# A change to a kernel

A Trainium2 kernel in raw Bass. Each change is traced through the code before it is run; then its result is given, and at the end why.

## The inputs

The reference program's inputs, by name, type and shape:

~~~text
L0_attn_hidden_states: float32 [8, 512, 128]
L0_attn_Wq: float32 [128, 128]
L0_attn_Wk: float32 [128, 128]
L0_attn_Wv: float32 [128, 128]
L0_attn_Wo: float32 [128, 128]
L0_ffn_gate_w: float32 [8, 128]
L0_ffn_expert_bias: float32 [8]
L0_ffn_w_up: float32 [8, 176, 128]
L0_ffn_w_down: float32 [8, 128, 176]
L0_ffn_shared_w_up: float32 [176, 128]
L0_ffn_shared_w_down: float32 [128, 176]
~~~

## The kernel

This version passes the check below. Parts that the changes do not touch are left out, as marked.

~~~python
from contextlib import ExitStack
import numpy as np
import concourse.bass as bass
from concourse import mybir
F32 = mybir.dt.float32
BF16 = mybir.dt.bfloat16
U32 = mybir.dt.uint32
ALU = mybir.AluOpType
ACT = mybir.ActivationFunctionType
AX = mybir.AxisListType
P = 128
BATCH, SEQ, DIM = 8, 512, 128
HEADS = 16
HEAD = DIM // HEADS
CHUNKS = SEQ // P
GROUP = 4
GROUPS = HEADS // GROUP
EXPERTS, HID = 8, 176
TAIL = HID - P
TAIL_ROWS = 64
PAIRS = EXPERTS // 2
EPS = 1e-5
PARTS = 3
Q_PART = [0, 1, 2, 0, 1, 0]
K_PART = [0, 0, 0, 1, 1, 2]
SCORE_ROWS = HEAD * len(Q_PART)
HALF_ROWS = 64
LEAD = 6
VCOLS = 32
ROW_BYTES_SEM = 16
SLOT_DMAS = 2 * len(Q_PART)
SCALE = float(HEAD) ** 0.5
(UT1, OT, Y, X1T, GATE, SH_MAIN, SH_TAIL, XE0, XE1, XE2, UP0, UP1, UPT0, XE3, UP2, UP3, UPT1,
 UP4, UP5, UPT2, UP6, UP7, UPT3, DOWN) = range(24)
POST_USES = 25
XE_USE = [XE0, XE1, XE2, XE3]
UP_USE = [(UP0, UP1, UPT0), (UP2, UP3, UPT1), (UP4, UP5, UPT2), (UP6, UP7, UPT3)]
AUX_FIRST, AUX_USES = 6, 9
AUX_PROJ = [0, 1, 3, 4, 5]
AUX_NEGMAX = {1: 2, 2: 6, 3: 7}
def build_layer(nc, x, x_t, rope, consts, w_qkv, w_o, gate_w, bias, up_main, up_tail, down_main, down_tail,
                sh_up, sh_down, out):
    with ExitStack() as ctx:
        def sb(name, shape, dt=F32):
            return ctx.enter_context(nc.sbuf_tensor(name, shape, dt))
        def psum(name, shape, dt=F32):
            return ctx.enter_context(nc.psum_tensor(name, shape, dt))
        def sem(name):
            return ctx.enter_context(nc.semaphore(name))
        exp_ps = psum("exp_ps", [P, 2, SEQ])
        max_ps = psum("max_ps", [P, 2, SEQ])
        pv_ps = psum("pv_ps", [P, SEQ])
        aux_ps = psum("aux_ps", [P, SEQ])
        post_ps = psum("post_ps", [P, 2, SEQ])
# ... lines 55 to 85 left out
        x1t = sb("x1t", [P, SEQ])
# ... lines 87 to 103 left out
        upt_f = stage[:, 1024:1024 + EXPERTS * TAIL_ROWS].rearrange("p (e n) -> p e n", e=EXPERTS)
        dnm_f = stage[:, 1536:1536 + EXPERTS * DIM].rearrange("p (e n) -> p e n", e=EXPERTS)
        dnt_f = stage[:, 2560:2560 + PAIRS * DIM].rearrange("p (e n) -> p e n", e=PAIRS)
        sh_relu = sb("sh_relu", [P, 2, SEQ])
        sh_hid = sh_relu
        wqkv_sb = sb("wqkv_sb", [P, 5, DIM])
        wo_sb = sb("wo_sb", [P, DIM])
        gate_sb = sb("gate_sb", [P, EXPERTS])
        upm = sb("upm", [P, EXPERTS, P], BF16)
        upt = sb("upt", [P, EXPERTS, TAIL_ROWS], BF16)
        dnm = sb("dnm", [P, EXPERTS, DIM], BF16)
        dnt = sb("dnt", [P, PAIRS, DIM], BF16)
        shup_sb = sb("shup_sb", [P, HID])
        shdn_sb = sb("shdn_sb", [P, 2, DIM])
        qkv_w_loaded = sem("qkv_w_loaded")
        post_w_loaded = sem("post_w_loaded")
        weights_cast = sem("weights_cast")
        ones_set = sem("ones_set")
        ident_cast = sem("ident_cast")
        xt_loaded = sem("xt_loaded")
        xtok_loaded = sem("xtok_loaded")
        proj_filled = sem("proj_filled")
        negrow_filled = sem("negrow_filled")
# ... lines 127 to 143 left out
        post_filled = sem("post_filled")
# ... lines 145 to 154 left out
        sh_ready = sem("sh_ready")
        stored = sem("stored")
        ROUTE_STEPS = 7
        def at_least(eng, s, value):
            if isinstance(value, int) and value <= 0:
                return
            eng.wait_ge(s, value)
        def aux_proj(b, first, k):
            return k if first else AUX_USES * b + (AUX_FIRST - AUX_USES + AUX_PROJ[k])
        def aux_negmax(b, g, last):
            if g == 0:
                return AUX_USES * b + (AUX_FIRST - 1)
            return AUX_USES * b + (AUX_FIRST + (g - 1 if last else AUX_NEGMAX[g]))
        def post_full(c, n):
            return POST_USES * c + (n + 2)
        def wait_post_bank(eng, c, n):
            at_least(eng, post_drained[n % 2], (13 * c + (n // 2 + 1)) if n % 2 == 0 else (12 * c + n // 2))
        def wait_post_drained(eng, c, n):
            eng.wait_ge(post_drained[n % 2], (13 * c + (n // 2 + 2)) if n % 2 == 0 else (12 * c + (n // 2 + 1)))
        part_dram = nc.dram_tensor("part_dram", (2, 2, PARTS, P, SEQ), BF16, kind="Internal").ap()
# ... lines 175 to 179 left out
        def _(sp):
            def load_xt(b, first):
                if not first:
                    sp.wait_ge(proj_filled, 5 * b)
                sp.dma_start(xt[:, :], xt_v[b]).then_inc(xt_loaded, 16)
            def load_xtok(c):
                at_least(sp, stats_done[0], 4 * c)
                sp.dma_start(xtok[:, :, :], x_v[c]).then_inc(xtok_loaded, 16)
            def store_part(b, par, which, n):
                sp.wait_ge((part0_done, part1_done, part2_done)[n], 2 * b + which + 1)
                sp.dma_start(part_dram[par, which, n], part[:, which, n, :]).then_inc(part_stored[which][n], 16)
            def place_part(b, par, which, n):
                op = (q_op, k_op)[which]
                sp.wait_ge(part_stored[which][n], 16 * b + 16)
                src = part_dram[par, which, n].rearrange("(a c d) s -> c d a s", c=2, d=HEAD)
                for slot, part_of in enumerate((Q_PART, K_PART)[which]):
                    if part_of != n:
                        continue
                    for hp in range(2):
                        row = HALF_ROWS * hp + HEAD * slot
                        sp.dma_start(op[row:row + HEAD, par, :, :], src[hp]).then_inc((q_placed, k_placed)[which], 16)
            def place_q_k(b, par, first):
                if not first:
                    at_least(sp, exp_filled, 64 * (b - 1))
                    at_least(sp, max_filled, 64 * (b - 1))
                store_part(b, par, 0, 0)
                store_part(b, par, 0, 1)
                place_part(b, par, 0, 0)
                store_part(b, par, 0, 2)
                place_part(b, par, 0, 1)
                store_part(b, par, 1, 0)
                place_part(b, par, 0, 2)
                store_part(b, par, 1, 1)
                place_part(b, par, 1, 0)
                place_part(b, par, 1, 1)
                store_part(b, par, 1, 2)
                place_part(b, par, 1, 2)
            def place_negmax(b, par, g, last=False):
                sp.wait_ge(aux_drained, aux_negmax(b, g, last) + 1)
                for hp in range(2):
                    for a in range(2):
                        src = PARTS * (2 * hp + a)
                        row = HALF_ROWS * hp + SCORE_ROWS
                        sp.dma_start(q_op[row:row + PARTS, par, 2 * g + a, :], negrow[src:src + PARTS, g % 2, :])\
                          .then_inc(negmax_placed[g % 2], 16)
            def iteration(b, par, first, last):
                if not last:
                    load_xt(b + 1, False)
                if not first:
                    load_xtok(b - 1)
                place_negmax(b, par, 1, last)
                if not last:
                    place_q_k(b + 1, 1 - par, False)
                place_negmax(b, par, 2, last)
                place_negmax(b, par, 3, last)
                if not last:
                    place_negmax(b + 1, 1 - par, 0)
            load_xt(0, True)
            sp.dma_start(wqkv_sb[:, :, :], w_qkv.rearrange("j d o -> d j o")).then_inc(qkv_w_loaded, 16)
            sp.dma_start(cos_sin[:, :, :], rope.rearrange("j d s -> d j s")).then_inc(qkv_w_loaded, 16)
            sp.dma_start(ident[:, :], consts[:, 0:P]).then_inc(qkv_w_loaded, 16)
            sp.dma_start(eid[:, :, :], consts[:, P:P + CHUNKS * EXPERTS].rearrange("p (c e) -> p c e", c=CHUNKS))\
              .then_inc(qkv_w_loaded, 16)
            sp.wait_ge(ones_set, 5)
            place_q_k(0, 0, True)
            place_negmax(0, 0, 0)
            for dst, src in ((wo_sb[:, :], w_o), (gate_sb[:, :], gate_w), (bias_sb[:, :, :], bias),
                             (upm_f[:, :, :], up_main), (upt_f[:, :, :], up_tail), (dnm_f[:, :, :], down_main),
                             (dnt_f[0:TAIL, :, :], down_tail[:, 0]),
                             (dnt_f[TAIL_ROWS:TAIL_ROWS + TAIL, :, :], down_tail[:, 1]),
                             (shup_sb[:, :], sh_up), (shdn_sb[:, 0, :], sh_down[0:P, :]),
                             (shdn_sb[0:TAIL, 1, :], sh_down[P:HID, :])):
                sp.dma_start(dst, src).then_inc(post_w_loaded, 16)
            iteration(0, 0, True, False)
            with sp.Fori(1, BATCH - 2, 2) as i:
                for u in range(2):
                    iteration(i + u, (1 + u) % 2, False, False)
            iteration(BATCH - 1, (BATCH - 1) % 2, False, True)
            load_xtok(BATCH - 1)
        @block.tensor
        def _(pe):
            mm = nc.tensor.matmul
            def project(b, first, k):
                if k == 0:
                    pe.wait_ge(xt_loaded, 16 * b + 16)
                    if first:
                        pe.wait_ge(qkv_w_loaded, 64)
                at_least(pe, aux_drained, aux_proj(b, first, k))
                if k < 4:
                    mm(aux_ps[:, :], wqkv_sb[:, k, :], xt[:, :], start=True, stop=True).then_inc(proj_filled, 1)
                    return
                for c in range(CHUNKS):
                    last = mm(aux_ps[:, P * c:P * c + P], xt[:, P * c:P * c + P], wqkv_sb[:, 4, :],
                              start=True, stop=True)
                last.then_inc(proj_filled, 1)
            def max_scores(b, par, h, c):
                if h == 0 and c == 0:
                    pe.wait_ge(q_placed, 16 * SLOT_DMAS * (b + 1))
                    pe.wait_ge(k_placed, 16 * SLOT_DMAS * (b + 1))
                at_least(pe, max_taken, 64 * b + (4 * h + c - 1))
                r = HALF_ROWS * (h % 2)
                mm(max_ps[:, c % 2, :], q_op[r:r + SCORE_ROWS, par, h // 2, P * c:P * c + P],
                   k_op[r:r + SCORE_ROWS, par, h // 2, :], start=True, stop=True).then_inc(max_filled, 1)
            def exp_scores(b, par, h, c):
                if h % GROUP == 0 and c == 0:
                    g = h // GROUP
                    pe.wait_ge(negmax_placed[g % 2], 128 * b + 64 * (g // 2 + 1))
                at_least(pe, probs_ready, 64 * b + (4 * h + c - 1))
                r = HALF_ROWS * (h % 2)
                rows = SCORE_ROWS + PARTS
                mm(exp_ps[:, c % 2, :], k_op[r:r + rows, par, h // 2, P * c:P * c + P],
                   q_op[r:r + rows, par, h // 2, :], start=True, stop=True).then_inc(exp_filled, 1)
            def negmax_rows(b, g, last=False):
                pe.wait_ge(negsplit, 16 * b + 4 * (g + 1))
                pe.wait_ge(aux_drained, aux_negmax(b, g, last))
                for c in range(CHUNKS):
                    t = nc.tensor.transpose(aux_bf[0:12, P * c:P * c + P],
                                            negpart[:, g % 2, c].rearrange("p a b n -> p (a b n)"), ident_bf[:, :])
                t.then_inc(negrow_filled, 1)
            def values(b, par, s):
                g, c = s // GROUP - 1, s % GROUP
                if g < 0:
                    par = 1 - par
                if s == GROUP:
                    pe.wait_ge(aux_drained, v_drained[0])
                pe.wait_ge(probs_ready, 64 * b + (16 * g + 13 + c))
                if g >= 0 and g % 2 == 0 and c == 0:
                    at_least(pe, u_ready, 2 * b + g // 2)
                for j in range(GROUP):
                    h = GROUP * (g % GROUPS) + j
                    m = mm(pv_ps[VCOLS * j:VCOLS * j + VCOLS, :], v_op[:, par, HEADS * c + h, :],
                           probs[:, g % 2, j, c, :], start=(g % 2 == 0 and c == 0),
                           stop=(g % 2 == 1 and c == CHUNKS - 1))
                m.then_inc(pv_done, 1)
            def transposes(dst, src, filled):
                for c in range(CHUNKS):
                    t = nc.tensor.transpose(dst[:, P * c:P * c + P], src(c), ident[:, :])
                t.then_inc(filled, 1)
            def u_half0(b):
                pe.wait_ge(u_ready, 2 * b + 1)
                at_least(pe, post_drained[0], 13 * b)
                transposes(post_ps[:, 0, :], lambda c: u_sb[:, 0, P * c:P * c + P], post_filled)
            def post(c, n):
# ... lines 323 to 327 left out
                elif n == OT:
                    wait_post_drained(pe, c, UT1)
                    transposes(bank, lambda k: o_sb[:, k, :], post_filled)
                elif n == Y:
                    wait_post_drained(pe, c, OT)
                    for k in range(CHUNKS):
                        m = mm(bank[:, P * k:P * k + P], ot_sb[:, P * k:P * k + P], wo_sb[:, :], start=True, stop=True)
                    m.then_inc(post_filled, 1)
                elif n == X1T:
                    pe.wait_ge(norm_step[0], 4 * c + 4)
                    transposes(bank, lambda k: x1[:, k, :], post_filled)
                elif n == GATE:
                    wait_post_drained(pe, c, X1T)
                    for k in range(CHUNKS):
                        m = mm(bank[:, EXPERTS * k:EXPERTS * k + EXPERTS], x1t[:, P * k:P * k + P], gate_sb[:, :],
                               start=True, stop=True)
                    m.then_inc(post_filled, 1)
                elif n == SH_MAIN:
                    mm(bank, shup_sb[:, 0:P], x1t[:, :], start=True, stop=True).then_inc(post_filled, 1)
                elif n == SH_TAIL:
                    mm(bank[0:TAIL, :], shup_sb[:, P:HID], x1t[:, :], start=True, stop=True).then_inc(post_filled, 1)
                elif n in XE_USE:
                    pair = XE_USE.index(n)
                    pe.wait_ge(xe_ready, 8 * c + 2 * pair + 2)
                    bank_bf = bank.bitcast(BF16)
                    for e in range(2):
                        for k in range(CHUNKS):
                            t = nc.tensor.transpose(bank_bf[:, SEQ * e + P * k:SEQ * e + P * k + P],
                                                    xe[:, pair % 2, e, k, :], ident_bf[:, :])
                    t.then_inc(post_filled, 1)
                elif n == DOWN:
                    pe.wait_ge(hid_ready, 4 * c + 4)
                    pe.wait_ge(sh_ready, 2 * c + 2)
                    for k in range(CHUNKS):
                        dst, tok = bank[:, P * k:P * k + P], slice(P * k, P * k + P)
                        for e in range(EXPERTS):
                            mm(dst, hid[:, e // 2, e % 2, tok], dnm[:, e, :], start=(e == 0), stop=False)
                        for pair in range(PAIRS):
                            mm(dst, hid[:, pair, 2, tok], dnt[:, pair, :], start=False, stop=False)
                        mm(dst, sh_hid[:, 0, tok], shdn_sb[:, 0, :], start=False, stop=False)
                        m = mm(dst, sh_hid[0:TAIL, 1, tok], shdn_sb[0:TAIL, 1, :], start=False, stop=True)
                    m.then_inc(post_filled, 1)
                else:
                    pair = [n in uses for uses in UP_USE].index(True)
                    kind = UP_USE[pair].index(n)
                    wait_post_drained(pe, c, XE_USE[pair])
                    if kind < 2:
                        e = 2 * pair + kind
                        mm(bank, upm[:, e, :], xet[:, e, :], start=True, stop=True).then_inc(post_filled, 1)
                    else:
                        for half in range(2):
                            e = 2 * pair + half
                            r = TAIL_ROWS * half
                            m = mm(bank[r:r + TAIL_ROWS, :], upt[:, e, :], xet[:, e, :], start=True, stop=True)
                        m.then_inc(post_filled, 1)
            def misc(b, s, half, first, last):
                at = (s, half)
                if not last and at in PROJ_AT:
                    project(b + 1, False, PROJ_AT[at])
                if at in NEGMAX_AT:
                    g = NEGMAX_AT[at]
                    if g:
                        negmax_rows(b, g, last)
                    elif not last:
                        negmax_rows(b + 1, 0)
                if not first:
                    for n in POST_AT.get(at, ()):
                        post(b - 1, n)
                if at == (15, 1):
                    u_half0(b)
            v_drained = [0]
            def iteration(b, par, first, last):
                v_drained[0] = aux_proj(b, first, 4) + 1
                for s in range(HEADS):
                    for half in range(2):
                        for c in (2 * half, 2 * half + 1):
                            exp_scores(b, par, s, c)
                        hm = s + LEAD
                        for c in (2 * half, 2 * half + 1):
                            if hm < HEADS:
                                max_scores(b, par, hm, c)
                            elif not last:
                                max_scores(b + 1, 1 - par, hm - HEADS, c)
                        misc(b, s, half, first, last)
                    if s >= GROUP or not first:
                        values(b, par, s)
            for k in range(5):
                project(0, True, k)
            for h in range(LEAD):
                for c in range(CHUNKS):
                    max_scores(0, 0, h, c)
                if h == GROUP:
                    pe.wait_ge(ident_cast, 1)
                    negmax_rows(0, 0)
            pe.wait_ge(ones_set, 5)
            iteration(0, 0, True, False)
            pe.wait_ge(weights_cast, 4)
            pe.wait_ge(post_w_loaded, 16 * 11)
            with pe.Fori(1, BATCH - 2, 2) as i:
                for u in range(2):
                    iteration(i + u, (1 + u) % 2, False, False)
            iteration(BATCH - 1, (BATCH - 1) % 2, False, True)
            for s in range(GROUP):
                values(BATCH, BATCH % 2, s)
            for n in range(POST_USES - 1):
                post(BATCH - 1, n)
        @block.scalar
        def _(act):
            def probabilities(b, s, c):
                act.wait_ge(exp_filled, 64 * b + (4 * s + c + 1))
                g = s // GROUP
                if s % GROUP == 0:
                    at_least(act, pv_done, 16 * b + (4 * (g - 2) + c + 1))
                nc.scalar.activation(probs[:, g % 2, s % GROUP, c, :], exp_ps[:, c % 2, :], ACT.Exp,
                                     scale=SCALE).then_inc(probs_ready, 1)
            def take_v(b, par, first):
                act.wait_ge(proj_filled, 5 * b + 5)
                if first:
                    act.wait_ge(ones_set, 5)
                at_least(act, pv_done, 16 * (b - 1))
                src = aux_ps[:, :].rearrange("p (a w j d) -> p w a j d", w=2, j=GROUP, d=HEAD)
                dst = v_op[:, par, :, :].rearrange("p (a w j) n -> p w a j n", w=2, j=GROUP)
                for w in range(2):
                    off = (HEAD + 1) * w
                    m = nc.scalar.activation(dst[:, w, :, :, off:off + HEAD], src[:, w], ACT.Copy)
                m.then_inc(aux_drained, 1)
            def take_negmax_rows(b, g):
                act.wait_ge(negrow_filled, 4 * b + g + 1)
                at_least(act, negmax_placed[g % 2], 128 * b + 64 * (g // 2))
                nc.scalar.activation(negrow[:, g % 2, :], aux_bf[0:12, 0:SEQ], ACT.Copy).then_inc(aux_drained, 1)
            def first_part(b, which):
                act.wait_ge(rope_done, 2 * b + which + 1)
                at_least(act, (q_placed, k_placed)[which], 16 * SLOT_DMAS * b)
                nc.scalar.activation(part[:, which, 0, :], roped[:, which, :], ACT.Copy).then_inc(part0_done, 1)
            def second_part(b, which):
                act.wait_ge(remain_done, 2 * b + which + 1)
                nc.scalar.activation(part[:, which, 1, :], remain[:, which, :], ACT.Copy).then_inc(part1_done, 1)
            def take_u(b, half):
                act.wait_ge(pv_done, 16 * b + 8 * (half + 1))
                at_least(act, post_filled, POST_USES * (b - 1) + 1 if half == 0 else POST_USES * b)
                nc.scalar.activation(u_sb[:, half, :], pv_ps[:, :], ACT.Copy).then_inc(u_ready, 1)
            def post(c, n):
                act.wait_ge(post_filled, post_full(c, n))
                bank = post_ps[:, n % 2, :]
                done = post_drained[n % 2]
                if n == OT:
                    nc.scalar.activation(ot_sb[:, :], bank, ACT.Copy).then_inc(done, 1)
                elif n == X1T:
                    nc.scalar.activation(x1t[:, :], bank, ACT.Copy).then_inc(done, 1)
                elif n == GATE:
                    at_least(act, route_step, ROUTE_STEPS * c)
                    nc.scalar.activation(gexp[:, :, :].rearrange("p c e -> p (c e)"), bank[:, 0:CHUNKS * EXPERTS],
                                         ACT.Exp, scale=-1.0).then_inc(done, 1)
                elif n == SH_MAIN:
                    nc.scalar.activation(sh_relu[:, 0, :], bank, ACT.Relu).then_inc(done, 1)
                elif n == SH_TAIL:
                    nc.scalar.activation(sh_relu[0:TAIL, 1, :], bank[0:TAIL, :], ACT.Relu).then_inc(done, 1)
                elif n in XE_USE:
                    pair = XE_USE.index(n)
                    nc.scalar.activation(xet[:, 2 * pair:2 * pair + 2, :].rearrange("p e s -> p (e s)"),
                                         bank.bitcast(BF16), ACT.Copy).then_inc(done, 1)
                else:
                    pair = [n in uses for uses in UP_USE].index(True)
                    kind = UP_USE[pair].index(n)
                    if kind == 0:
                        at_least(act, hid_ready, 4 * c + max(pair - 1, 0))
                    nc.scalar.activation(relu_bf[:, pair % 2, kind, :], bank, ACT.Relu).then_inc(done, 1)
            def square_shared(c):
                wait_post_drained(act, c, SH_TAIL)
                wait_post_drained(act, c, SH_MAIN)
                nc.scalar.activation(sh_hid[:, 0, :], sh_relu[:, 0, :], ACT.Square).then_inc(sh_ready, 1)
                nc.scalar.activation(sh_hid[0:TAIL, 1, :], sh_relu[0:TAIL, 1, :], ACT.Square).then_inc(sh_ready, 1)
            def misc(b, par, s, half, first, last):
                at = (s, half)
                if at in ((4, 0), (12, 0)):
                    if s == 12:
                        take_u(b, 0)
                    elif not first:
                        take_u(b - 1, 1)
                if not last:
                    if at == (4, 0):
                        take_v(b + 1, 1 - par, False)
                    for what, when in ((first_part, ((3, 0), (4, 1))), (second_part, ((3, 1), (5, 1)))):
                        if at in when:
                            what(b + 1, when.index(at))
                if at in NEGMAX_AT:
                    g = NEGMAX_AT[at]
                    if g:
                        take_negmax_rows(b, g)
                    elif not last:
                        take_negmax_rows(b + 1, 0)
                if not first:
                    for n in POST_AT.get(at, ()):
                        if n in ACT_POST:
                            post(b - 1, n)
                    if at == (8, 1):
                        square_shared(b - 1)
            def iteration(b, par, first, last):
                for s in range(HEADS):
                    for half in range(2):
                        for c in (2 * half, 2 * half + 1):
                            probabilities(b, s, c)
                        misc(b, par, s, half, first, last)
# ... lines 531 to 548 left out
        def _(dve):
            def wait_alone(s, value):
                dve.wait_ge(s, value)
                nc.vector.memset(carrier[:, :], 0.0)
            def row_max(b, h, c):
                dve.wait_ge(max_filled, 64 * b + (4 * h + c + 1))
                j = h % GROUP
                nc.vector.tensor_reduce(negmax[:, (h // GROUP) % 2, c, j % 2, j // 2:j // 2 + 1], max_ps[:, c % 2, :],
                                        AX.X, ALU.max, negate=True).then_inc(max_taken, 1)
            def split_negmax(b, g):
                w = g % 2
                m, r = negmax[:, w], negrem[:, w]
                dst = [negpart[:, w, :, :, :, n] for n in range(PARTS)]
                dve.wait_ge(max_taken, 64 * b + 16 * (g + 1))
                at_least(dve, negrow_filled, 4 * b + (g - 1))
                nc.vector.tensor_copy(dst[0], m).then_inc(negsplit, 1)
                dve.wait_ge(negsplit, 16 * b + 4 * g + 1)
                nc.vector.tensor_tensor(r, m, dst[0], ALU.subtract).then_inc(negsplit, 1)
                dve.wait_ge(negsplit, 16 * b + 4 * g + 2)
                nc.vector.tensor_copy(dst[1], r).then_inc(negsplit, 1)
                dve.wait_ge(negsplit, 16 * b + 4 * g + 3)
                nc.vector.tensor_tensor(dst[2], r, dst[1], ALU.subtract).then_inc(negsplit, 1)
            def turn(b, k):
                dve.wait_ge(proj_filled, 5 * b + k + 1)
                at_least(dve, part2_done, 2 * b)
                nc.vector.tensor_tensor(turned[:, k // 2, k % 2, :], aux_ps[:, :], cos_sin[:, k % 2, :],
                                        ALU.mult).then_inc(aux_drained, 1)
            def normalise_o(c, half, full, done):
                bank = post_ps[:, 0, :]
                dve.wait_ge(post_filled, full)
                v = bank.rearrange("p (a n) -> p a n", n=VCOLS)
                nc.vector.reciprocal(recip[:, half], v[:, :, HEAD:2 * HEAD + 2:HEAD + 1]).then_inc(recip_done, 1)
                dve.wait_ge(recip_done, 2 * c + half + 1)
                at_least(dve, post_filled, POST_USES * c)
                for w in range(2):
# ... lines 584 to 588 left out
                    m = nc.vector.tensor_tensor(dst, src, r.to_broadcast([P, CHUNKS, GROUP, HEAD]), ALU.mult)
                m.then_inc(done, 1)
            def add_and_stats(c, which, n):
                dve.wait_ge(post_filled, post_full(c, n))
                at_least(dve, norm_step[which], 4 * c)
                if which == 0:
                    dve.wait_ge(xtok_loaded, 16 * c + 16)
                other = (xtok, x1)[which]
                nc.vector.tensor_tensor(res[:, which].rearrange("p c d -> p (c d)"), post_ps[:, n % 2, :],
                                        other[:, :, :].rearrange("p c d -> p (c d)"), ALU.add)\
                  .then_inc(post_drained[n % 2], 1)
                wait_post_drained(dve, c, n)
                for k in range(CHUNKS):
                    nc.vector.bn_stats(stats[:, which, k, :], res[:, which, k, :]).then_inc(stats_done[which], 1)
# ... lines 603 to 605 left out
            def route(c):
                base = ROUTE_STEPS * c
                wait_post_drained(dve, c, GATE)
                nc.vector.tensor_scalar(gden[:, :, :], gexp[:, :, :], 1.0, None, ALU.add).then_inc(route_step, 1)
                dve.wait_ge(route_step, base + 1)
                nc.vector.reciprocal(score[:, :, :], gden[:, :, :]).then_inc(route_step, 1)
                dve.wait_ge(route_step, base + 2)
                nc.vector.tensor_tensor(biased[:, :, :], score[:, :, :], bias_sb[:, :, :], ALU.add)\
                  .then_inc(route_step, 1)
# ... lines 615 to 621 left out
                m.then_inc(route_step, 1)
                dve.wait_ge(route_step, base + 5)
                for w in range(2):
                    m = nc.vector.tensor_tensor(pick[:, w], eid[:, :, :],
                                                top_id[:, :, w:w + 1].to_broadcast([P, CHUNKS, EXPERTS]), ALU.is_equal)
                m.then_inc(route_step, 1)
                dve.wait_ge(route_step, base + 6)
                nc.vector.tensor_tensor(picked[:, :, :], pick[:, 0], pick[:, 1], ALU.add).then_inc(route_step, 1)
                dve.wait_ge(route_step, base + 7)
                at_least(dve, xe_ready, 8 * c)
                nc.vector.tensor_tensor(gated[:, :, :], picked[:, :, :], score[:, :, :], ALU.mult)\
                  .then_inc(gated_ready, 1)
            def take_xet(c, n):
                dve.wait_ge(post_filled, post_full(c, n))
                pair = XE_USE.index(n)
                nc.vector.tensor_copy(xet[:, 2 * pair:2 * pair + 2, :].rearrange("p e s -> p (e s)"),
                                      post_ps[:, n % 2, :].bitcast(BF16)).then_inc(post_drained[n % 2], 1)
            def square_hidden(c, pair):
                for n in UP_USE[pair][1:]:
                    wait_post_drained(dve, c, n)
                src = relu_bf[:, pair % 2].rearrange("p k s -> p (k s)")
                nc.vector.tensor_tensor(hid[:, pair].rearrange("p k s -> p (k s)"), src, src, ALU.mult)\
                  .then_inc(hid_ready, 1)
            def post(c, n):
                if n == UT1:
                    normalise_o(c, 1, post_full(c, UT1), post_drained[0])
                elif n == Y:
                    add_and_stats(c, 0, Y)
                elif n in XE_USE:
                    take_xet(c, n)
                elif n == DOWN:
                    add_and_stats(c, 1, DOWN)
            def misc(b, s, half, first, last):
                at = (s, half)
                if not last and at in PROJ_AT and PROJ_AT[at] < 4:
                    turn(b + 1, PROJ_AT[at])
                if half == 1 and (s + LEAD) % GROUP == GROUP - 1:
                    g = (s + LEAD) // GROUP
                    if g < GROUPS:
                        split_negmax(b, g)
                    elif not last:
                        split_negmax(b + 1, 0)
                if not first:
                    for n in POST_AT.get(at, ()):
                        if n in DVE_POST:
                            post(b - 1, n)
                    if at == (8, 0):
                        route(b - 1)
                    if at in SQUARE_AT:
                        square_hidden(b - 1, SQUARE_AT.index(at))
                if at == (15, 1):
                    normalise_o(b, 0, POST_USES * b + 1, post_drained[0])
            def iteration(b, first, last):
                for s in range(HEADS):
                    for half in range(2):
                        hm = s + LEAD
                        for c in (2 * half, 2 * half + 1):
                            if hm < HEADS:
                                row_max(b, hm, c)
                            elif not last:
                                row_max(b + 1, hm - HEADS, c)
                        misc(b, s, half, first, last)
            dve.wait_ge(qkv_w_loaded, 64)
            nc.vector.tensor_copy(ident_bf[:, :], ident[:, :]).then_inc(ident_cast, 1)
            for k in range(4):
                turn(0, k)
            for h in range(LEAD):
                for c in range(CHUNKS):
                    row_max(0, h, c)
                if h == GROUP - 1:
                    split_negmax(0, 0)
            iteration(0, True, False)
            dve.wait_ge(post_w_loaded, 16 * 11)
            with dve.Fori(1, BATCH - 2, 2) as i:
                for u in range(2):
                    iteration(i + u, False, False)
            iteration(BATCH - 1, False, True)
            for n in range(POST_USES - 1):
                if n in DVE_POST:
                    post(BATCH - 1, n)
                if n == SH_TAIL:
                    route(BATCH - 1)
                for pair in range(PAIRS):
# ... lines 705 to 707 left out
        def _(pool):
            def rope_sum(b, which):
                pool.wait_ge(aux_drained, rope_ready[which])
                nc.gpsimd.tensor_tensor(roped[:, which, :], turned[:, which, 0, :], turned[:, which, 1, :], ALU.add)\
                  .then_inc(rope_done, 1)
            def remainder(b, which):
                pool.wait_ge(part0_done, 2 * b + which + 1)
                pool.wait_ge(rope_done, 2 * b + which + 1)
                nc.gpsimd.tensor_tensor(remain[:, which, :], roped[:, which, :], part[:, which, 0, :], ALU.subtract)\
                  .then_inc(remain_done, 1)
            def third_part(b, which):
                pool.wait_ge(part1_done, 2 * b + which + 1)
                pool.wait_ge(remain_done, 2 * b + which + 1)
                nc.gpsimd.tensor_tensor(part[:, which, 2, :], remain[:, which, :], part[:, which, 1, :], ALU.subtract)\
                  .then_inc(part2_done, 1)
            rope_ready = [0, 0]
            def split_q_k(b, first):
                for which in range(2):
                    rope_ready[which] = aux_proj(b, first, 2 * which + 1) + 1
                rope_sum(b, 0)
                remainder(b, 0)
                rope_sum(b, 1)
                third_part(b, 0)
                remainder(b, 1)
                third_part(b, 1)
            def normalise(c, which):
                step, base = norm_step[which], 4 * c
                pool.wait_ge(aggr_done[which], 4 * c + 4)
                nc.gpsimd.tensor_tensor(res[:, which], res[:, which],
                                        mv[:, which, :, 0:1].to_broadcast([P, CHUNKS, DIM]), ALU.subtract)\
                  .then_inc(step, 1)
                nc.gpsimd.tensor_scalar(veps[:, which, :], mv[:, which, :, 1], EPS, 1.0, ALU.add, ALU.mult)\
                  .then_inc(step, 1)
                pool.wait_ge(step, base + 2)
                nc.gpsimd.tensor_tensor(rstd[:, which, :], veps[:, which, :], half_neg[:, :], ALU.pow).then_inc(step, 1)
                pool.wait_ge(step, base + 3)
                if which == 0:
                    at_least(pool, post_filled, POST_USES * c)
# ... lines 746 to 751 left out
            def scale_tokens(c):
                pool.wait_ge(gated_ready, c + 1)
                pool.wait_ge(norm_step[0], 4 * c + 4)
                for e in range(EXPERTS):
                    pair = e // 2
                    if e % 2 == 0:
                        at_least(pool, post_filled,
                                 post_full(c, XE_USE[pair - 2]) if pair >= 2 else POST_USES * c)
                    nc.gpsimd.tensor_tensor(xe[:, pair % 2, e % 2], x1[:, :, :],
                                            gated[:, :, e:e + 1].to_broadcast([P, CHUNKS, DIM]), ALU.mult)\
                      .then_inc(xe_ready, 1)
            def finish(c):
                normalise(c, 1)
                pool.wait_ge(norm_step[1], 4 * c + 4)
                pool.dma_start(out_v[c], y_out[:, :, :]).then_inc(stored, 16)
            def iteration(b, first, last):
                if not last:
                    split_q_k(b + 1, False)
                if not first:
                    normalise(b - 1, 0)
                    scale_tokens(b - 1)
                    finish(b - 1)
            nc.gpsimd.memset(k_op[:, :, :, :], 1.0).then_inc(ones_set, 1)
            nc.gpsimd.memset(v_op[:, :, :, :], 0.0).then_inc(ones_set, 1)
            nc.gpsimd.memset(dnt_f[:, :, :], 0.0).then_inc(ones_set, 1)
            nc.gpsimd.memset(half_neg[:, :], -0.5).then_inc(ones_set, 1)
            pool.wait_ge(ones_set, 2)
            v = v_op[:, :, :, :].rearrange("p t (a w j) n -> p t w a j n", w=2, j=GROUP)
            for t in range(2):
                for w in range(2):
                    col = HEAD + (HEAD + 1) * w
                    m = nc.gpsimd.memset(v[:, t, w, :, :, col:col + 1], 1.0)
            m.then_inc(ones_set, 1)
            split_q_k(0, True)
            pool.wait_ge(post_w_loaded, 16 * 11)
            for dst, src in ((upm, upm_f), (upt, upt_f), (dnm, dnm_f), (dnt, dnt_f)):
                nc.gpsimd.tensor_copy(dst[:, :, :], src[:, :, :]).then_inc(weights_cast, 1)
            iteration(0, True, False)
            with pool.Fori(1, BATCH - 2, 2) as i:
                for u in range(2):
                    iteration(i + u, False, False)
            iteration(BATCH - 1, False, True)
            normalise(BATCH - 1, 0)
            scale_tokens(BATCH - 1)
            finish(BATCH - 1)
            pool.wait_ge(stored, 16 * BATCH)
PROJ_AT = {(1, 1): 0, (2, 0): 1, (3, 0): 2, (3, 1): 3, (4, 0): 4}
NEGMAX_AT = {(2, 1): 1, (6, 1): 2, (10, 1): 3, (14, 1): 0}
POST_AT = {(4, 1): (UT1,), (5, 0): (OT,), (5, 1): (Y,), (7, 0): (X1T,), (7, 1): (GATE, SH_MAIN), (8, 0): (SH_TAIL,),
           (9, 1): (XE0,), (10, 0): (XE1,), (10, 1): (XE2, UP0), (11, 0): (UP1, UPT0), (11, 1): (XE3, UP2),
           (12, 0): (UP3, UPT1), (12, 1): (UP4, UP5), (13, 0): (UPT2,), (13, 1): (UP6,), (14, 0): (UP7, UPT3),
           (15, 0): (DOWN,)}
DVE_POST = (UT1, Y, XE1, XE3, DOWN)
ACT_POST = (OT, X1T, GATE, SH_MAIN, SH_TAIL, XE0, XE2) + sum(UP_USE, ())
SQUARE_AT = ((11, 1), (12, 1), (13, 1), (14, 1))
def shape_constants():
    f = np.float32
    base = f(10000.0 * (SEQ / 256.0) ** (HEAD / (HEAD - 2)))
    inv_freq = (f(1.0) / base ** (np.arange(0, HEAD, 2, dtype=f) / f(HEAD))).astype(f)
    angle = np.arange(SEQ, dtype=f)[None, :] * np.tile(inv_freq, 2 * HEADS)[:, None]
    sign = np.tile(np.repeat(np.array([-1.0, 1.0], f), HEAD // 2), HEADS)[:, None]
    rope = np.stack([np.cos(angle), sign * np.sin(angle)]).astype(f)
    numbers = np.tile(np.arange(EXPERTS, dtype=f), (P, CHUNKS))
    return rope, np.concatenate([np.eye(P, dtype=f), numbers], axis=1)
def kernel(**inputs):
# ... lines 817 to 827 left out
    arrays = {
# ... lines 829 to 831 left out
        "consts": consts,
        "w_qkv": np.stack([wq.T, wq[rotated].T, wk.T, wk[rotated].T, wv.T]),
        "w_o": g["attn_Wo"].T,
        "gate_w": g["ffn_gate_w"].T,
        "bias": np.broadcast_to(g["ffn_expert_bias"], (P, CHUNKS, EXPERTS)),
        "up_main": up_t[:, :, :P],
        "up_tail": np.pad(up_t[:, :, P:], ((0, 0), (0, 0), (0, TAIL_ROWS - TAIL))),
        "down_main": down_t[:, :P].transpose(1, 0, 2),
        "down_tail": down_t[:, P:].reshape(PAIRS, 2, TAIL, DIM).transpose(2, 1, 0, 3),
        "sh_up": g["ffn_shared_w_up"].T,
        "sh_down": g["ffn_shared_w_down"].T,
    }
    nc = bacc.Bacc("TRN2", target_bir_lowering=False, num_devices=1)
    args, sent = {}, {}
    for name, a in arrays.items():
        a = np.ascontiguousarray(a)
        sent[f"in_{name}"] = a
        args[name] = nc.dram_tensor(f"in_{name}", a.shape, mybir.dt.from_np(a.dtype), kind="ExternalInput").ap()
    out = nc.dram_tensor("out_y", (BATCH * SEQ, DIM), F32, kind="ExternalOutput").ap()
# ... lines 851 to 854 left out
~~~

## The check

Each version is built for the chip and then run in the instruction-level simulator with its race detector on. The run must end, and the outputs must be finite and agree with the reference within bounds. A version can fail by a data race, a semaphore race, a deadlock, NaN or inf, wrong values, a read of memory that it has not written, or a refusal by the build. The simulator fills memory that was never written with NaN and refuses most reads of bytes that still belong to an earlier tile.

## Change 1, to the kernel above

~~~diff
--- before.py
+++ after.py
@@ -25,7 +25,7 @@
 K_PART = [0, 0, 0, 1, 1, 2]
 SCORE_ROWS = HEAD * len(Q_PART)
 HALF_ROWS = 64
-LEAD = 6
+LEAD = 7
 VCOLS = 32
 ROW_BYTES_SEM = 16
 SLOT_DMAS = 2 * len(Q_PART)
@@ -36,8 +36,8 @@
 XE_USE = [XE0, XE1, XE2, XE3]
 UP_USE = [(UP0, UP1, UPT0), (UP2, UP3, UPT1), (UP4, UP5, UPT2), (UP6, UP7, UPT3)]
 AUX_FIRST, AUX_USES = 6, 9
-AUX_PROJ = [0, 1, 3, 4, 5]
-AUX_NEGMAX = {1: 2, 2: 6, 3: 7}
+AUX_PROJ = [0, 2, 3, 4, 5]
+AUX_NEGMAX = {1: 1, 2: 6, 3: 7}
 def build_layer(nc, x, x_t, rope, consts, w_qkv, w_o, gate_w, bias, up_main, up_tail, down_main, down_tail,
                 sh_up, sh_down, out):
     with ExitStack() as ctx:
@@ -113,7 +113,7 @@
         upt = sb("upt", [P, EXPERTS, TAIL_ROWS], BF16)
         dnm = sb("dnm", [P, EXPERTS, DIM], BF16)
         dnt = sb("dnt", [P, PAIRS, DIM], BF16)
-        shup_sb = sb("shup_sb", [P, HID])
+        shup_sb = sb("shup_sb", [P, P + TAIL_ROWS])
         shdn_sb = sb("shdn_sb", [P, 2, DIM])
         qkv_w_loaded = sem("qkv_w_loaded")
         post_w_loaded = sem("post_w_loaded")
@@ -248,7 +248,8 @@
                              (dnt_f[0:TAIL, :, :], down_tail[:, 0]),
                              (dnt_f[TAIL_ROWS:TAIL_ROWS + TAIL, :, :], down_tail[:, 1]),
                              (shup_sb[:, :], sh_up), (shdn_sb[:, 0, :], sh_down[0:P, :]),
-                             (shdn_sb[0:TAIL, 1, :], sh_down[P:HID, :])):
+                             (shdn_sb[0:TAIL, 1, :], sh_down[P:HID, :]),
+                             (shdn_sb[TAIL_ROWS:TAIL_ROWS + TAIL, 1, :], sh_down[P:HID, :])):
                 sp.dma_start(dst, src).then_inc(post_w_loaded, 16)
             iteration(0, 0, True, False)
             with sp.Fori(1, BATCH - 2, 2) as i:
@@ -345,7 +346,11 @@
                 elif n == SH_MAIN:
                     mm(bank, shup_sb[:, 0:P], x1t[:, :], start=True, stop=True).then_inc(post_filled, 1)
                 elif n == SH_TAIL:
-                    mm(bank[0:TAIL, :], shup_sb[:, P:HID], x1t[:, :], start=True, stop=True).then_inc(post_filled, 1)
+                    for half in range(2):
+                        row = TAIL_ROWS * half
+                        m = mm(bank[row:row + TAIL_ROWS, 0:SEQ // 2], shup_sb[:, P:P + TAIL_ROWS],
+                               x1t[:, SEQ // 2 * half:SEQ // 2 * (half + 1)], start=True, stop=True)
+                    m.then_inc(post_filled, 1)
                 elif n in XE_USE:
                     pair = XE_USE.index(n)
                     pe.wait_ge(xe_ready, 8 * c + 2 * pair + 2)
@@ -365,7 +370,9 @@
                         for pair in range(PAIRS):
                             mm(dst, hid[:, pair, 2, tok], dnt[:, pair, :], start=False, stop=False)
                         mm(dst, sh_hid[:, 0, tok], shdn_sb[:, 0, :], start=False, stop=False)
-                        m = mm(dst, sh_hid[0:TAIL, 1, tok], shdn_sb[0:TAIL, 1, :], start=False, stop=True)
+                        row, col = TAIL_ROWS * (k // 2), P * (k % 2)
+                        m = mm(dst, sh_hid[row:row + TAIL, 1, col:col + P], shdn_sb[row:row + TAIL, 1, :],
+                               start=False, stop=True)
                     m.then_inc(post_filled, 1)
                 else:
                     pair = [n in uses for uses in UP_USE].index(True)
@@ -400,17 +407,16 @@
                 v_drained[0] = aux_proj(b, first, 4) + 1
                 for s in range(HEADS):
                     for half in range(2):
+                        hm = s + LEAD
                         for c in (2 * half, 2 * half + 1):
                             exp_scores(b, par, s, c)
-                        hm = s + LEAD
-                        for c in (2 * half, 2 * half + 1):
                             if hm < HEADS:
                                 max_scores(b, par, hm, c)
                             elif not last:
                                 max_scores(b + 1, 1 - par, hm - HEADS, c)
                         misc(b, s, half, first, last)
-                    if s >= GROUP or not first:
-                        values(b, par, s)
+                        if half == 0 and (s >= GROUP or not first):
+                            values(b, par, s)
             for k in range(5):
                 project(0, True, k)
             for h in range(LEAD):
@@ -422,7 +428,7 @@
             pe.wait_ge(ones_set, 5)
             iteration(0, 0, True, False)
             pe.wait_ge(weights_cast, 4)
-            pe.wait_ge(post_w_loaded, 16 * 11)
+            pe.wait_ge(post_w_loaded, 16 * 12)
             with pe.Fori(1, BATCH - 2, 2) as i:
                 for u in range(2):
                     iteration(i + u, (1 + u) % 2, False, False)
@@ -481,7 +487,7 @@
                 elif n == SH_MAIN:
                     nc.scalar.activation(sh_relu[:, 0, :], bank, ACT.Relu).then_inc(done, 1)
                 elif n == SH_TAIL:
-                    nc.scalar.activation(sh_relu[0:TAIL, 1, :], bank[0:TAIL, :], ACT.Relu).then_inc(done, 1)
+                    nc.scalar.activation(sh_relu[:, 1, 0:SEQ // 2], bank[:, 0:SEQ // 2], ACT.Relu).then_inc(done, 1)
                 elif n in XE_USE:
                     pair = XE_USE.index(n)
                     nc.scalar.activation(xet[:, 2 * pair:2 * pair + 2, :].rearrange("p e s -> p (e s)"),
@@ -496,18 +502,18 @@
                 wait_post_drained(act, c, SH_TAIL)
                 wait_post_drained(act, c, SH_MAIN)
                 nc.scalar.activation(sh_hid[:, 0, :], sh_relu[:, 0, :], ACT.Square).then_inc(sh_ready, 1)
-                nc.scalar.activation(sh_hid[0:TAIL, 1, :], sh_relu[0:TAIL, 1, :], ACT.Square).then_inc(sh_ready, 1)
+                nc.scalar.activation(sh_hid[:, 1, 0:SEQ // 2], sh_relu[:, 1, 0:SEQ // 2], ACT.Square).then_inc(sh_ready, 1)
             def misc(b, par, s, half, first, last):
                 at = (s, half)
-                if at in ((4, 0), (12, 0)):
-                    if s == 12:
+                if at in ((3, 1), (11, 1)):
+                    if s == 11:
                         take_u(b, 0)
                     elif not first:
                         take_u(b - 1, 1)
                 if not last:
                     if at == (4, 0):
                         take_v(b + 1, 1 - par, False)
-                    for what, when in ((first_part, ((3, 0), (4, 1))), (second_part, ((3, 1), (5, 1)))):
+                    for what, when in ((first_part, ((3, 0), (4, 0))), (second_part, ((3, 1), (5, 0)))):
                         if at in when:
                             what(b + 1, when.index(at))
                 if at in NEGMAX_AT:
@@ -691,7 +697,7 @@
                 if h == GROUP - 1:
                     split_negmax(0, 0)
             iteration(0, True, False)
-            dve.wait_ge(post_w_loaded, 16 * 11)
+            dve.wait_ge(post_w_loaded, 16 * 12)
             with dve.Fori(1, BATCH - 2, 2) as i:
                 for u in range(2):
                     iteration(i + u, False, False)
@@ -783,7 +789,7 @@
                     m = nc.gpsimd.memset(v[:, t, w, :, :, col:col + 1], 1.0)
             m.then_inc(ones_set, 1)
             split_q_k(0, True)
-            pool.wait_ge(post_w_loaded, 16 * 11)
+            pool.wait_ge(post_w_loaded, 16 * 12)
             for dst, src in ((upm, upm_f), (upt, upt_f), (dnm, dnm_f), (dnt, dnt_f)):
                 nc.gpsimd.tensor_copy(dst[:, :, :], src[:, :, :]).then_inc(weights_cast, 1)
             iteration(0, True, False)
@@ -795,9 +801,9 @@
             scale_tokens(BATCH - 1)
             finish(BATCH - 1)
             pool.wait_ge(stored, 16 * BATCH)
-PROJ_AT = {(1, 1): 0, (2, 0): 1, (3, 0): 2, (3, 1): 3, (4, 0): 4}
-NEGMAX_AT = {(2, 1): 1, (6, 1): 2, (10, 1): 3, (14, 1): 0}
-POST_AT = {(4, 1): (UT1,), (5, 0): (OT,), (5, 1): (Y,), (7, 0): (X1T,), (7, 1): (GATE, SH_MAIN), (8, 0): (SH_TAIL,),
+PROJ_AT = {(1, 0): 0, (2, 0): 1, (2, 1): 2, (3, 0): 3, (4, 0): 4}
+NEGMAX_AT = {(1, 1): 1, (5, 1): 2, (9, 1): 3, (13, 1): 0}
+POST_AT = {(4, 0): (UT1,), (4, 1): (OT,), (5, 0): (Y,), (7, 0): (X1T,), (7, 1): (GATE, SH_MAIN), (8, 0): (SH_TAIL,),
            (9, 1): (XE0,), (10, 0): (XE1,), (10, 1): (XE2, UP0), (11, 0): (UP1, UPT0), (11, 1): (XE3, UP2),
            (12, 0): (UP3, UPT1), (12, 1): (UP4, UP5), (13, 0): (UPT2,), (13, 1): (UP6,), (14, 0): (UP7, UPT3),
            (15, 0): (DOWN,)}
@@ -838,7 +844,7 @@
         "up_tail": np.pad(up_t[:, :, P:], ((0, 0), (0, 0), (0, TAIL_ROWS - TAIL))),
         "down_main": down_t[:, :P].transpose(1, 0, 2),
         "down_tail": down_t[:, P:].reshape(PAIRS, 2, TAIL, DIM).transpose(2, 1, 0, 3),
-        "sh_up": g["ffn_shared_w_up"].T,
+        "sh_up": np.pad(g["ffn_shared_w_up"].T, ((0, 0), (0, TAIL_ROWS - TAIL))),
         "sh_down": g["ffn_shared_w_down"].T,
     }
     nc = bacc.Bacc("TRN2", target_bir_lowering=False, num_devices=1)
~~~

### Trace

1. The hunks, in order.
- `LEAD` 6→7: the distance between the max scores and the exp scores.
- `AUX_PROJ`, `AUX_NEGMAX`: use numbers of the one bank `aux_ps`, counted in `aux_drained`.
- `shup_sb` becomes [128, 192]; a twelfth weight DMA fills `shdn_sb[64:112, 1]`.
- PE `SH_TAIL`: two matmuls into rows 0-63 and 64-127, columns 0-255. `DOWN` reads its tail operands at row 0 or 64.
- PE `iteration`: exp and max alternate per chunk; `values` moves behind half 0.
- `post_w_loaded` waits go from 16*11 to 16*12 on PE, DVE and Pool.
- ACT: Relu and Square of the tail on 128 partitions; `take_u` at (3,1) and (11,1); `first_part` and `second_part` at (4,0) and (5,0).
- `PROJ_AT`, `NEGMAX_AT`, `POST_AT` move; `sh_up` is padded.

2. Aux numbering. In a middle iteration PE fills in this order: project 0 at (1,0), negmax 1 at (1,1), project 1 at (2,0), 2 at (2,1), 3 at (3,0), v at (4,0), negmax 2 at (5,1), 3 at (9,1), next 0 at (13,1). Positions are 0,1,2,3,4,5,6,7,8. The tables give projects 0,2,3,4,5 and negmax 1,6,7. For g=0 of b+1 the formula gives 9(b+1)+5 = 9b+14, which is 9b+6+8. For b=0 the bases are project(1,0)=6, negmax(0,1)=7, project(1,1)=8. The last batch has only negmax 1,2,3 at `g - 1`: 69, 70, 71 for b=7, following next-0 of batch 6 at 68. Every position agrees.

3. Does Pool read `turned` too soon? `rope_ready[which] = aux_proj(b, first, 2 * which + 1) + 1` gives positions 2 and 4 plus one, so turns 0,1 and 0..3 have drained. Each fill waits for the previous drain, so ACT and DVE increments of `aux_drained` cannot swap.

4. `LEAD`=7 on DVE: `(s + LEAD) % GROUP == GROUP - 1` holds at s=0,4,8,12, with g=1,2,3,4. Split 1 at (0,1) waits `max_taken` 64b+32; row_max of head 7, chunk 3 is issued just before it in (0,1). PE transposes at (1,1), (5,1), (9,1), (13,1), each one s later. Split of (b+1,0) at (12,1) waits `negrow_filled` 4(b+1)-1 = 4b+3, met by negmax 2 at (5,1), the last reader of `negpart` slot 0. Split 3 waits 4b+2, met at (1,1). In the prologue heads 0..6 run, split at h=3, transposes at h=4. No cycle there.

5. Can the earlier first max score of b+1 hang? Head 16 now comes at s=9, half 0, waiting `q_placed` and `k_placed` 192(b+2). SP places after `place_negmax(b,1)`, which needs only (1,1). The parts need ACT through (5,0) and Pool's `third_part`. Pool runs `split_q_k(b+1)` before `normalise(b-1,0)`, and DVE turns end at (3,0). All precede s=9. Slot reuse: SP waits `exp_filled` and `max_filled` 64b, the end of b-1.

6. Negmax placement. exp at s=4, 8, 12 needs groups 1, 2, 3, transposed at s=1, 5, 9. `take_negmax_rows(b,1)` waits `negmax_placed[1]` 128b, all of b-1. Group 3 waits 128b+64, so two groups never share that semaphore in flight.

7. ACT at (3,0): `first_part(b+1,0)` needs rope_sum 0, from the turn at (2,0). At (3,1): `second_part` 0 needs remainder 0. At (4,0): `take_v` needs project 4 from PE (4,0), then `first_part` 1 needs rope_sum 1, which needs remainder 0 and the turn at (3,0). At (5,0): remain 1 needs `third_part` 0, which needs part1 from (3,1). While ACT stands at (4,0), PE can go on: exp(4,2) needs 64b+17 and exp(4,3) 64b+18, and ACT has produced 64b+18. Nothing that ACT waits for lies behind its own slot.

8. `values` moved. s=4 waits `probs_ready` 64b+13 and s=7 64b+16, both from head 3. `take_u(b-1,1)` at ACT (3,1) waits `pv_done` 16b: iteration 0 gives 12, and s=0..3 of iteration 1 give 16; values(3) is issued after PE (3,0). `values(4)` waits `u_ready` 2b, produced at (3,1). At (11,1) `take_u(b,0)` waits 16b+8, the value of s=11 after PE (11,0); `values(12)` waits `u_ready` 2b+1. Had `take_u` stayed at (4,0), its order would still hold, since it precedes the s=4 wait only by data. `u_sb` half 1 is guarded by `post_filled` 25(b-1), all uses of b-2.

9. `v_op` overwrite: `take_v(b+1)` waits `pv_done` 16b, so the four g=-1 values with old parity are finished. The `probs` overwrite at s=4 waits 16b-4+c+1, met by s=c. At s=8 it waits 16b+c+1, met by s=4+c. The last batch ends with `values(8, 0, s)` using parity 1, as batch 7 does.

10. Posts. UT1 at (4,0) needs `u_ready` 2b from (3,1); its PE branch is left out in part. DVE drains it at (4,0), OT runs at (4,1) on PE and ACT, and Y at (5,0) waits for OT's drain. The order of n is unchanged, so the 13 and 12 counts stay valid. Unseen lines in `post`, `normalise_o`, `add_and_stats`, `normalise`, `route` and `kernel` are not guessed at.

11. Alternating exp and max. The head parities now differ, so the two use different row tiles (0 and 64). The Trainium skill's PSUM page warns of row tiles writing one bank; these write `exp_ps` and `max_ps`, separate banks. Reuse of a bank waits for its reader: `4 * h + c - 1` means all but the latest chunk is taken, so chunk c-2 is gone from bank c%2.

12. SH_TAIL. Width 128+64=192 equals 176+16 of the pad. The two outputs cover disjoint quadrants of bank 0, each with start; the skill's PSUM page limits the flag's clearing to the quadrants written, so neither disturbs the other. The increment sits on the later matmul, and matmuls complete in program order. Rows 48-63 and 112-127 come out zero. Relu reads 128 rows by 256 columns, all written, and the fp32 SBUF output is legal for ACT.

13. DOWN. k=0,1 read row 0 with columns 0 and 128; k=2,3 read row 64 with columns 0 and 128, holding tokens 256-383 and 384-511. Stationary and moving operands both start at 64 with 48 rows, an allowed row position. Between a row-0 tail and a row-64 tail into this bank stand full 128-row matmuls using all row groups. `sh_ready` 2c+2 covers both squares. Overwriting `sh_relu` for the next batch waits for a fill beyond DOWN.

14. Weights: the tuple now has 12 DMAs, and all three printed waits say 16*12. `shdn_sb[64:112, 1]` is written before PE's wait; rows 48-63 of that plane are never read. SBUF grows by 64 bytes per partition.

15. Weighing: no fault was found. The riskiest new access is the PE write of group g=2 into `pv_ps` at (12,0), earlier than before, against ACT's read in `take_u(b,0)`; `at_least(pe, u_ready, 2 * b + g // 2)` closes it with the read now at (11,1). The remaining doubt lies in the left-out lines and the fp32 tail tile at row 64. The forecast is a pass.

Verdict before the run: it passes the check (chance of passing: 88 in 100).

### Result

The version failed with a data race.

~~~text
PsumBankConflict: PSUM bank conflict (core 0): PE WRITE(post_ps) and the earlier PE WRITE(post_ps) both use PSUM bank 7, partitions 0-31, and nothing orders them: the earlier instruction is PE instruction #551 and engine PE is only synchronized with PE instructions through #519. PSUM collision: two Tensor Engine matmuls from different row tiles (stationary operands at SBUF partitions 0 and 64, tiling mode 64x128) write the same PSUM bank quadrant (partitions 0-127 and 0-127) without ordering. The PE array runs different row tiles of one tiling mode concurrently; on trn2 this is NRT error 1004 (PSUM_COLLISION) at 4 or more fp32 columns per matmul and silently wrong sums at 1-2 columns.
Prior Instruction I-1692 :  PE Matmult out=[dt.float32@post_ps_set+640:[[1024, 128], [1, 128]]] in=[dt.float32@shdn_sb_set+128:[[256, 48], [1, 128]], dt.float32@sh_relu_set+640:[[1024, 48], [1, 128]]] start_tensor_calc=False stop_tensor_calc=True tile_size=(64, 128) tile_position=(0, 0) 
Current Instruction I-1706 :  PE Matmult out=[dt.float32@post_ps_set+768:[[1024, 128], [1, 128]]] in=[dt.float32@shdn_sb_set+16512:[[256, 48], [1, 128]], dt.float32@sh_relu_set+66048:[[1024, 48], [1, 128]]] start_tensor_calc=False stop_tensor_calc=True tile_size=(64, 128) tile_position=(64, 0) 
~~~

## Trying a fix

The message names two tail matmuls of `DOWN` in `post_ps` bank 7. The prior one, offset 640 = 512 + 128, is k=1 and reads `sh_hid` from partition 0; the current one, offset 768, is k=2 and reads from partition 64. The change set this off with `row = TAIL_ROWS * (k // 2)`. The 13 full-height matmuls between them did not count as ordering for this check, and PE is synchronized only through #519, before #551. Step 13 wrongly took them as a separation. The repair makes PE wait for k=1's completion before k=2's tail. `post_filled` cannot carry this without changing its count of uses, so a new semaphore rises once per batch. The two `SH_TAIL` matmuls both read from partition 0; reuses of `exp_ps` and `max_ps` wait for their readers. Neither needs mending.

~~~diff
--- before.py
+++ after.py
@@ -154,4 +154,5 @@
         hid_ready = sem("hid_ready")
         sh_ready = sem("sh_ready")
+        low_tails_done = sem("low_tails_done")
         stored = sem("stored")
         ROUTE_STEPS = 7
@@ -372,6 +373,10 @@
                         mm(dst, sh_hid[:, 0, tok], shdn_sb[:, 0, :], start=False, stop=False)
                         row, col = TAIL_ROWS * (k // 2), P * (k % 2)
+                        if k == 2:
+                            pe.wait_ge(low_tails_done, c + 1)
                         m = mm(dst, sh_hid[row:row + TAIL, 1, col:col + P], shdn_sb[row:row + TAIL, 1, :],
                                start=False, stop=True)
+                        if k == 1:
+                            m.then_inc(low_tails_done, 1)
                     m.then_inc(post_filled, 1)
                 else:
~~~

After batch c the new count is c + 1, raised by the k=1 tail, so the k=2 wait orders both row-0 tails before both row-64 tails. The next batch refills the bank only after it is drained. The increment precedes its wait on PE, so no cycle arises, and the last k still raises `post_filled` once. The main risks are a later fault that the first one hid and the left-out lines; the patch adds one semaphore and no memory. Chance of passing: 88 in 100.

The patched version passed the check.

The pass confirms that the new wait gives the order the check asked for; the patched version was not run on a chip. It cures the fault: `low_tails_done` puts completion of the k=1 tail before the k=2 tail. The row-64 tails stay as the change placed them. PE gives up queueing the k=2 tail, and all work behind it, ahead of that completion. No other printed place needs mending.

## Why change 1 failed

The rule comes from the Trainium skill's PSUM page: different row tiles may not write one bank × quadrant at the same time, and software must order them. Different columns do not help. Before the change, `sh_hid[0:TAIL, 1, tok]` was the tail operand for every k, so `DOWN` had no pair of row tiles to order.

Harm on a chip is unclear: 13 full-row matmuls separate the pair, and whether they keep the tiles apart was not tried.

The trace in hindsight. Step 13 went wrong. It saw the two row positions and closed them with "Between a row-0 tail and a row-64 tail into this bank stand full 128-row matmuls using all row groups". That took intervening matmuls for an ordering, while the code held no wait between the two tails and the PSUM page asks software to synchronise row tiles that write one bank.

Step 11 had the right rule in hand and holds for `exp_ps` and `max_ps`: it noted that they are separate banks and that reuse of each bank waits for its reader. Within each of these, heads of both parities do share a bank, and `at_least(pe, max_taken, ...)` and `at_least(pe, probs_ready, ...)` order them through a reader. Setting `DOWN` beside that shows the gap: one bank, four values of k, rows 0, 0, 64, 64, and both waits placed before the loop. The patched version puts a wait where the row changes.

Step 15 then named `pv_ps` as the riskiest access and left the row-64 tile as a remaining doubt.

To carry over. When a change moves a matmul's operands of 64 rows or fewer to another start partition, list every matmul that writes the same PSUM bank quadrant and find a semaphore wait or an explicit drain between those of different row tiles of one tiling mode; full-row matmuls in between did not count as ordering for this check.
